# A change to a kernel

A Trainium2 kernel in Tile. Each change is traced through the code before it is run; then its result is given, and at the end why.

## The inputs

The reference program's inputs, by name, type and shape:

~~~text
x: float32 [8, 384, 32, 32]
L0_conv_norm_w: float32 [384]
L0_conv_in_proj_w: float32 [768, 384]
L0_conv_conv1d_w: float32 [384, 4]
L0_conv_conv1d_b: float32 [384]
L0_conv_x_proj_w: float32 [56, 384]
L0_conv_dt_proj_w: float32 [384, 24]
L0_conv_dt_proj_b: float32 [384]
L0_conv_A_log: float32 [384, 16]
L0_conv_D_param: float32 [384]
L0_conv_out_proj_w: float32 [384, 384]
L0_conv_scale_mod: float32 [1]
L0_conv_dw_w: float32 [384, 3, 3]
L0_conv_dw_b: float32 [384]
L0_conv_res_scale: float32 [1]
L1_attn_Wq: float32 [384, 64]
L1_attn_Wk: float32 [384, 64]
L1_attn_Wv: float32 [384, 384]
L1_ffn_c_fc_1: float32 [1536, 32]
L1_ffn_c_fc_2: float32 [1, 12]
L1_ffn_c_proj_1: float32 [32, 1536]
L1_ffn_c_proj_2: float32 [12, 1]
~~~

## The kernel

This version passes the check below.

~~~python
import math
from contextlib import ExitStack
import concourse.bass as bass
import concourse.tile as tile
from concourse import mybir
from concourse._compat import with_exitstack
from concourse.masks import make_causal_mask, make_identity
F32 = mybir.dt.float32
AF = mybir.ActivationFunctionType
ALU = mybir.AluOpType
AX = mybir.AxisListType
P = 128
HB = 512
STEPS = [(1, 1), (1, 0), (0, 0), (0, 1)]
POOL_C = (1, 4, 7)
TMP, SIDE = 5, 5
RUSH = 3.0
START, LATER = -40.0, -8.0
class _Op:
    __slots__ = (
        "eng", "call", "args", "kw", "due", "rush", "seq", "cost", "tail", "bytes", "table", "batch", "tiles", "rank",
        "succ", "left", "ready",
    )
class _Engine:
    def __init__(self, plan, name, real):
        self._plan, self._name, self._real = plan, name, real
    def __getattr__(self, method):
        def record(*args, **kw):
            self._plan.add(self._name, getattr(self._real, method), method, args, kw)
        return record
class Plan:
    SETS = {
        AF.Exp: "natural_log_exp_and_others", AF.Ln: "natural_log_exp_and_others",
        AF.Silu: "silu_and_others", AF.Tanh: "silu_and_others", AF.Gelu: "gelu_and_others",
    }
    SWITCH = 1.3
    SPARE = 99
    HURRY = 16.0
    PATIENCE = 3.0
    HOP = 0.15
    RATE = 260e3
    AHEAD = 9.0
    FAR = 1 << 24
    def __init__(self, nc, tc):
        self.nc, self.tc = nc, tc
        self.ops = []
        self.due = 0.0
        self.rush = 0.0
        self.slots = {}
        self.tags = [None]
        self.batch = None
        self.tensor = _Engine(self, "tensor", nc.tensor)
        self.vector = _Engine(self, "vector", nc.vector)
        self.scalar = _Engine(self, "scalar", nc.scalar)
        self.gpsimd = _Engine(self, "gpsimd", nc.gpsimd)
        self.sync = _Engine(self, "sync", nc.sync)
    def tile(self, pool, shape, tag, bufs=1):
        if tag not in self.slots:
            self.slots[tag] = [
                pool.tile(shape, F32, tag=f"{tag}{i}", name=f"{tag}_{i}") for i in range(bufs)
            ]
        like = self.slots[tag][0]
        pattern, size = [], 1
        for n in reversed(shape[1:]):
            pattern.insert(0, (size, n))
            size *= n
        pattern.insert(0, (like.ap[0][0], shape[0]))
        self.tags.append(tag)
        return bass.AP(like.tensor, like.offset + (len(self.tags) - 1) * self.FAR, pattern)
    def _bind(self, t):
        if not isinstance(t, bass.AP) or t.offset < self.FAR:
            return t
        tile, off = divmod(t.offset, self.FAR)
        return bass.AP(self.slots[self.tags[tile]][self.slot[tile]].tensor, off, t.ap)
    def add(self, eng, call, method, args, kw):
        op = _Op()
        op.eng, op.call, op.args, op.kw = eng, call, args, kw
        op.due, op.rush, op.seq = self.due, self.rush, len(self.ops)
        outs = [args[0]] + [v for k, v in kw.items() if k == "accum_out"]
        ins = [v for v in args[1:] if isinstance(v, bass.AP)]
        ins += [v for k, v in kw.items() if k != "accum_out" and isinstance(v, bass.AP)]
        op.tiles = [(t, True) for t in outs] + [(t, False) for t in ins]
        n = max(math.prod(t.shape[1:]) for t in (outs[0], ins[0]) if len(t.shape) > 1) if ins else 1
        op.tail, op.bytes = self.HOP, 0
        op.table, op.batch = None, self.batch
        if method == "dma_start":
            op.bytes = math.prod(outs[0].shape) * 4
            op.cost = 0.45 if eng == "sync" else 1.0
        elif eng == "tensor":
            once = kw.get("is_transpose") or method == "transpose"
            narrow = outs[0].shape[0] <= 32
            op.cost = (1.3 if once else 0.95 if narrow else 2.0) * max(n, 64) / 1e3
            op.tail += 0.2
        elif eng == "vector":
            scan = method == "tensor_tensor_scan"
            op.cost = 0.14 + (2.09 if scan else 1.04) * n / 1e3
            if method in ("tensor_copy", "bn_aggr"):
                op.cost = 0.16
        elif eng == "scalar":
            aps = sum(1 for k, v in kw.items() if k in ("scale", "bias") and isinstance(v, bass.AP))
            op.cost = 0.21 + 0.714 * n / 1e3 + 0.05 * aps + 0.2 * ("accum_out" in kw)
            if method == "activation":
                op.table = self.SETS.get(args[2])
        elif eng == "gpsimd":
            op.cost = (0.45 + 1.0 * n / 1e3) if len(ins) == 1 else (0.1 + 2.3 * n / 1e3)
        self.ops.append(op)
    def spread(self, gen, a, e):
        marks = [len(self.ops)]
        for _ in gen:
            marks.append(len(self.ops))
        if marks[-1] < len(self.ops):
            marks.append(len(self.ops))
        k = len(marks) - 1
        for i in range(k):
            for op in self.ops[marks[i] : marks[i + 1]]:
                op.due = a + (e - a) * i / k
    def _span(self, t):
        dims = list(t.ap)
        tile, off = divmod(t.offset, self.FAR)
        if t.space != bass.MemoryType.DRAM:
            off %= dims[0][0]
            dims = dims[1:]
        lo = off + sum(min(0, s * (c - 1)) for s, c in dims)
        hi = off + sum(max(0, s * (c - 1)) for s, c in dims) + 1
        return tile, lo, hi
    def _link(self):
        self.ops.sort(key=lambda op: (op.due, op.seq))
        seen, users = {}, {}
        for op in self.ops:
            op.succ, op.left, op.ready = [], 0, 0.0
        for i, op in enumerate(self.ops):
            op.seq = i
            rush = op.rush
            preds = set()
            mine = set()
            for t, write in op.tiles:
                name, lo, hi = self._span(t)
                if not name:
                    continue
                if name not in seen:
                    seen[name] = ([], [])
                    users[name] = 0
                elif self.tags[name] == "w":
                    rush = max(rush, self.HURRY)
                mine.add(name)
                writes, reads = seen[name]
                if t.space == bass.MemoryType.PSUM:
                    lo, hi, write = lo // HB * HB, -(-hi // HB) * HB, True
                preds.update(o for l, h, o in writes if l < hi and lo < h)
                if write:
                    preds.update(o for l, h, o in reads if l < hi and lo < h)
                    writes[:] = [w for w in writes if w[0] < lo or w[1] > hi]
                    reads[:] = [r for r in reads if r[0] < lo or r[1] > hi]
                    writes.append((lo, hi, op))
                else:
                    reads.append((lo, hi, op))
            op.rank = (op.due - rush, i)
            op.tiles = mine
            for name in mine:
                users[name] += 1
            preds.discard(op)
            op.left = len(preds)
            for o in preds:
                o.succ.append(op)
        return users
    def order(self):
        users = self._link()
        tag_of, last = self.tags, {}
        free = {tag: [(0.0, i) for i in range(len(ts))] for tag, ts in self.slots.items()}
        queue = {tag: [] for tag in self.slots}
        for name in users:
            queue[tag_of[name]].append(name)
        self.slot = {}
        engines = ("tensor", "vector", "scalar", "gpsimd", "sync")
        clock = dict.fromkeys(engines, 0.0)
        cand = {e: [op for op in self.ops if op.eng == e and not op.left] for e in engines}
        table, kept = None, 0.0
        drained = 0.0
        batches = {}
        for op in self.ops:
            if op.batch is not None and op.table is not None:
                batches[op.batch] = batches.get(op.batch, 0) + 1
        batch = None
        started = []
        total = len(self.ops)
        def at(op):
            t = op.ready
            for name in op.tiles:
                if name in self.slot:
                    continue
                tag = tag_of[name]
                if not free[tag] or (queue[tag][0] != name and len(free[tag]) < self.SPARE):
                    return None
                t = max(t, min(free[tag])[0])
            if op.table not in (None, table) and batches.get(batch):
                t = max(t, kept + self.PATIENCE)
            return t
        while len(started) < total:
            best = None
            for e in engines:
                ts = [(at(op), op) for op in cand[e]]
                ts = [(t, op) for t, op in ts if t is not None]
                if not ts:
                    continue
                now = max(clock[e], min(t for t, _ in ts))
                if best is None or now < best[0]:
                    best = (now, e, ts)
            assert best, "no instruction can start"
            now, e, ts = best
            op = min((op for t, op in ts if t <= now), key=lambda op: op.rank)
            cand[e].remove(op)
            for name in op.tiles:
                if name in self.slot:
                    continue
                tag = tag_of[name]
                self.slot[name] = min(free[tag])[1]
                free[tag].remove(min(free[tag]))
                queue[tag].remove(name)
            cost = op.cost
            if op.table is not None and op.table != table:
                cost += self.SWITCH
                table = op.table
            started.append((now, op))
            end = clock[e] = now + cost
            done = end + op.tail
            if op.bytes:
                drained = max(drained, end + 0.3) + op.bytes / self.RATE
                done = drained + 1.6
                clock[e] = max(end, drained - self.AHEAD)
            if op.table is not None:
                kept, batch = end, op.batch
                if batch is not None:
                    batches[batch] -= 1
            for name in op.tiles:
                users[name] -= 1
                last[name] = max(last.get(name, 0.0), done)
                if not users[name]:
                    free[tag_of[name]].append((last[name], self.slot[name]))
            for o in op.succ:
                o.left -= 1
                o.ready = max(o.ready, end if o.eng == e and not op.bytes else done)
                if not o.left:
                    cand[o.eng].append(o)
        self.started = started
        return [op for _, op in started]
    def issue(self):
        table = None
        with self.tc.manual_schedule():
            for op in self.order():
                if op.table is not None and op.table != table:
                    table = op.table
                    self.nc.scalar.preload_act_table_set(table)
                args = [self._bind(v) for v in op.args]
                op.call(*args, **{k: self._bind(v) for k, v in op.kw.items()})
@with_exitstack
def conv_attn_kernel(
    ctx: ExitStack,
    tc: tile.TileContext,
    x: bass.AP,
    in_wT: bass.AP,
    out_wT: bass.AP,
    xp_wT: bass.AP,
    dt_wT: bass.AP,
    conv1d_w: bass.AP,
    dw_w: bass.AP,
    a_log: bass.AP,
    vecs: bass.AP,
    row: bass.AP,
    wq: bass.AP,
    wk: bass.AP,
    wv: bass.AP,
    fc1: bass.AP,
    cp1T: bass.AP,
    rope: bass.AP,
    out: bass.AP,
):
    nc = tc.nc
    NB, C, H, W = x.shape
    L = H * W
    NC = C // P
    NS = a_log.shape[1]
    R = dt_wT.shape[0]
    NX = xp_wT.shape[1]
    NJ = cp1T.shape[1]
    NI = C // NJ
    NF = cp1T.shape[0] // P
    NG = P // NJ
    CG = 16
    NE = P // CG
    SG = NS // NE
    NQ = 4
    NU = C // (NQ * CG)
    NT = HB // P
    HR = HB // W
    const = ctx.enter_context(tc.tile_pool(name="const", bufs=1))
    l0 = ctx.enter_context(tc.tile_pool(name="l0", bufs=1))
    l1 = ctx.enter_context(tc.tile_pool(name="l1", bufs=1))
    dram = ctx.enter_context(tc.tile_pool(name="dram", bufs=1, space=bass.MemoryType.DRAM))
    ps_y = ctx.enter_context(tc.tile_pool(name="ps_y", bufs=1, space=bass.MemoryType.PSUM))
    ps_b = ctx.enter_context(tc.tile_pool(name="ps_b", bufs=1, space=bass.MemoryType.PSUM))
    ps_w = ctx.enter_context(tc.tile_pool(name="ps_w", bufs=1, space=bass.MemoryType.PSUM))
    rota = ["w"]
    def bank():
        rota.append(rota.pop(0))
        if rota[-1] == "w":
            return plan.tile(ps_w, [P, HB], "w", 2)
        return plan.tile(ps_b, [P, HB], rota[-1])
    xv = x.rearrange("b (cc p) h w -> b p cc (h w)", p=P)
    ov = out.rearrange("b (cc p) h w -> b cc p (h w)", p=P)
    plan = Plan(nc, tc)
    ident = const.tile([P, P], F32, name="ident")
    make_identity(nc, ident)
    ones = const.tile([P, P], F32, name="ones")
    nc.vector.memset(ones, 1.0)
    eps = const.tile([P, 2], F32, name="eps")
    nc.vector.memset(eps[:, 0:1], 1e-6)
    nc.vector.memset(eps[:, 1:2], 1e-5)
    cmask = const.tile([P, P], F32, name="cmask")
    make_causal_mask(nc, cmask, -1e30)
    def weight(shape, nm):
        return plan.tile(const, shape, nm)
    def load(src, shape, nm, eng=plan.sync):
        t = weight(shape, nm)
        eng.dma_start(t, src)
        return t
    plan.due = START
    vec = load(vecs, [P, 5, NC], "vec")
    v_norm, v_cb, v_dtb, v_d, v_dwb = (vec[:, i] for i in range(5))
    plan.due = START + 0.2
    win = load(in_wT[:, :C].rearrange("(cc p) e -> p cc e", p=P), [P, NC, C], "win")
    cw = load(conv1d_w.rearrange("(cc p) k -> p cc k", p=P), [P, NC, 4], "cw")
    xp = load(xp_wT.rearrange("(cc p) e -> p cc e", p=P), [P, NC, NX], "xp")
    dtw = load(dt_wT, [R, C], "dtw")
    xps = weight([P, NC, NX], "xps")
    plan.vector.tensor_copy(xps[:, :, :R], xp[:, :, :R])
    for w in range(2):
        cols = slice(R + w * NS, R + (w + 1) * NS)
        for cc in range(NC):
            plan.vector.tensor_copy(
                xps[:, cc, cols].rearrange("p (n g) -> p n g", g=SG),
                xp[:, cc, cols].rearrange("p (g n) -> p n g", g=SG),
            )
    nega = weight([P, C // CG, SG], "nega")
    logs = a_log.rearrange("(j c q) n -> j q c n", c=CG, q=NQ)
    for j in range(C // CG // NQ):
        for q in range(NQ):
            for g in range(SG):
                plan.gpsimd.dma_start(
                    nega[:, j * NQ + q, g : g + 1], logs[j, q, :, g * NE : (g + 1) * NE]
                )
    negf = nega.rearrange("p j g -> p (j g)")
    plan.scalar.activation(negf, negf, AF.Exp)
    plan.vector.tensor_scalar_mul(negf, negf, -1.0)
    ddiag = weight([P, NC, P], "ddiag")
    turn = "p (r q) -> p q r"
    for cc in range(NC):
        plan.gpsimd.tensor_scalar(
            ddiag[:, cc].rearrange("p (q r) -> p q r", q=NQ), ident.rearrange(turn, q=NQ),
            v_d[:, cc : cc + 1], None, ALU.mult,
        )
    held = weight([P, CG], "held")
    plan.vector.reduce_sum(held, ident.rearrange("p (c n) -> p c n", n=NE), axis=AX.X)
    sel = weight([P, 2, 2 * CG], "sel")
    plan.vector.memset(sel, 0.0)
    for i in range(2):
        plan.vector.tensor_copy(sel[:, i, i * CG : (i + 1) * CG], held)
    plan.due = LATER
    row_sb = load(row.to_broadcast([P, row.shape[1]]), [P, row.shape[1]], "row_sb")
    rs = row_sb[:, 1:2]
    c2 = row_sb[:, 2 : 2 + NI]
    cp2 = row_sb[:, 2 + NI : 2 + 2 * NI]
    gs = weight([P, 2], "gs")
    plan.vector.tensor_mul(gs[:, 0:1], row_sb[:, 0:1], rs)
    plan.vector.tensor_scalar_mul(gs[:, 1:2], rs, 0.5)
    gsc, hrs = gs[:, 0:1], gs[:, 1:2]
    dww = load(dw_w.rearrange("(cc p) kh kw -> p cc (kh kw)", p=P), [P, NC, 9], "dww")
    raw = plan.tile(l0, [P, NQ, HB], "hs", 5).rearrange("p q t -> p (q t)")[:, : NC * C]
    raw = raw.rearrange("p (cc e) -> p cc e", cc=NC)
    plan.sync.dma_start(raw, in_wT[:, C:].rearrange("(cc p) e -> p cc e", p=P))
    wz = weight([P, NC, C], "wz")
    for cc in range(NC):
        for m in range(NC):
            cols = slice(m * P, (m + 1) * P)
            plan.gpsimd.tensor_copy(
                wz[:, cc, cols].rearrange("p (q r) -> p q r", q=NQ),
                raw[:, cc, cols].rearrange(turn, q=NQ),
            )
    wout = weight([P, NC, C], "wout")
    for cc in range(NC):
        plan.sync.dma_start(
            wout[:, cc], out_wT[cc * P : (cc + 1) * P].rearrange("(r q) e -> q r e", q=NQ)
        )
    wvs = load(wv.rearrange("(cc p) e -> p cc e", p=P), [P, NC, C], "wvs")
    fc1s = load(fc1, [P, NF // NG, P], "fc1s")
    cp1s = load(cp1T.rearrange("(fc p) j -> p fc j", p=P), [P, NF, NJ], "cp1s")
    qk = []
    K = wq.shape[1]
    for nm, w in (("wqs", wq), ("wks", wk)):
        t = weight([P, NC, 2 * K], nm)
        plan.sync.dma_start(t[:, :, :K], w.rearrange("(cc p) k -> p cc k", p=P))
        pairs = t.rearrange("p cc (r i two) -> p cc r i two", r=2, two=2)
        for cc in range(NC):
            plan.vector.tensor_scalar_mul(pairs[:, cc, 1, :, 0], pairs[:, cc, 0, :, 1], -1.0)
            plan.vector.tensor_copy(pairs[:, cc, 1, :, 1], pairs[:, cc, 0, :, 0])
        qk.append(t)
    wqs, wks = qk
    sscale = 1.0 / K**0.5
    fold = weight([P, P], "fold")
    for i in range(2):
        plan.vector.tensor_add(fold[:, i * K : (i + 1) * K], ident[:, :K], ident[:, K:])
    every = weight([P, NJ], "every")
    plan.vector.tensor_add(every, ident[:, :NJ], ident[:, NJ : 2 * NJ])
    for g in range(2, NG):
        plan.vector.tensor_add(every, every, ident[:, g * NJ : (g + 1) * NJ])
    emat = weight([P, NJ, NI], "emat")
    plan.vector.tensor_mul(
        emat,
        every.unsqueeze(2).to_broadcast([P, NJ, NI]),
        cp2.unsqueeze(1).to_broadcast([P, NJ, NI]),
    )
    emat = emat.rearrange("p j i -> p (j i)")
    carry = weight([P, NU * SG, NQ], "carry")
    xn_t, u_t, z_t = {}, {}, {}
    def tmp():
        return plan.tile(l0, [P, HB], "tmp", TMP)
    def load_x(b, h):
        xt = [tmp() for _ in range(NC)]
        for cc in range(NC):
            plan.sync.dma_start(xt[cc], xv[b, :, cc, h * HB : (h + 1) * HB])
        return xt
    def norm_in(b, h):
        xt = load_x(b, h)
        yield
        if b not in xn_t:
            xn_t[b] = plan.tile(l0, [P, NC, L], "xn")
            u_t[b] = plan.tile(l0, [P, NC, L], "u")
        xn, u = xn_t[b], u_t[b]
        cols = slice(h * HB, (h + 1) * HB)
        ms = bank()
        for cc in range(NC):
            plan.scalar.square(xn[:, cc, cols], xt[cc])
            plan.tensor.matmul(ms, ones, xn[:, cc, cols], start=cc == 0, stop=cc == NC - 1)
        plan.scalar.activation(ms, ms, AF.Ln, bias=eps[:, 0:1], scale=1.0 / C)
        plan.scalar.activation(ms, ms, AF.Exp, scale=-0.5)
        for cc in range(NC):
            plan.vector.scalar_tensor_tensor(
                xn[:, cc, cols], xt[cc], v_norm[:, cc : cc + 1], ms, ALU.mult, ALU.mult
            )
        yield
        for m in range(NC):
            pu = bank()
            for cc in range(NC):
                plan.tensor.matmul(
                    pu, win[:, cc, m * P : (m + 1) * P], xn[:, cc, cols],
                    start=cc == 0, stop=cc == NC - 1,
                )
            plan.scalar.copy(u[:, m, cols], pu)
            yield
    sg_t = {}
    def conv(b, h):
        xn = xn_t[b]
        for cc in range(NC):
            img = xn[:, cc].rearrange("p (h w) -> p h w", w=W)
            cols = slice(h * HB, (h + 1) * HB)
            pc = bank()
            sv = pc.rearrange("p (h w) -> p h w", w=W)
            plan.scalar.activation(
                pc, xn[:, cc, cols], AF.Identity,
                bias=v_dwb[:, cc : cc + 1], scale=dww[:, cc, 4:5],
            )
            for k in (0, 1, 2, 3, 5, 6, 7, 8):
                dy, dx = k // 3 - 1, k % 3 - 1
                r0, r1 = max(h * HR, -dy), min((h + 1) * HR, H - dy)
                c0, c1 = max(0, -dx), min(W, W - dx)
                o = sv[:, r0 - h * HR : r1 - h * HR, c0:c1]
                plan.vector.scalar_tensor_tensor(
                    o, img[:, r0 + dy : r1 + dy, c0 + dx : c1 + dx],
                    dww[:, cc, k : k + 1], o, ALU.mult, ALU.add,
                )
            sg = sg_t[b, h, cc] = tmp()
            plan.scalar.copy(sg, pc)
            yield
    lx_t, zs_t = {}, {}
    def local(b, h):
        cols = slice(h * HB, (h + 1) * HB)
        lx = lx_t[b, h] = plan.tile(dram, [C, HB], "lx", 4)
        for cc in range(NC):
            xt = tmp()
            plan.sync.dma_start(xt, xv[b, :, cc, cols])
            sg = sg_t[b, h, cc]
            plan.scalar.activation(sg, sg, AF.Identity, bias=hrs, scale=hrs)
            plan.gpsimd.tensor_mul(sg, sg, xn_t[b][:, cc, cols])
            plan.gpsimd.tensor_add(xt, xt, sg)
            plan.sync.dma_start(lx[cc * P : (cc + 1) * P], xt)
            yield
    def gate(b, h):
        z = z_t[b, h] = plan.tile(l0, [P, NC, HB], "uc", 2)
        for m in range(NC):
            pz = bank()
            for cc in range(NC):
                plan.tensor.matmul(
                    pz, wz[:, cc, m * P : (m + 1) * P],
                    xn_t[b][:, cc, h * HB : (h + 1) * HB],
                    start=cc == 0, stop=cc == NC - 1,
                )
            plan.scalar.copy(z[:, m], pz)
            yield
    def keep_gate(b, h):
        zs = zs_t[b, h] = plan.tile(dram, [P, NC, HB], "zs", 4)
        plan.sync.dma_start(zs, z_t[b, h])
    uc_t, prep_t = {}, {}
    def conv_tokens(b, si):
        d, h = STEPS[si]
        t0 = h * HB
        u = u_t[b]
        uc = uc_t[b, si] = plan.tile(l0, [P, NC, HB], "uc", 2)
        for cc in range(NC):
            pc = bank()
            plan.scalar.activation(
                pc, u[:, cc, t0 : t0 + HB], AF.Identity,
                bias=v_cb[:, cc : cc + 1], scale=cw[:, cc, 3:4],
            )
            for k in (2, 1, 0):
                s = k - 3 if d == 0 else 3 - k
                a, e = max(t0, -s), min(t0 + HB, L - s)
                o = pc[:, a - t0 : e - t0]
                plan.vector.scalar_tensor_tensor(
                    o, u[:, cc, a + s : e + s], cw[:, cc, k : k + 1], o, ALU.mult, ALU.add
                )
            plan.scalar.copy(uc[:, cc], pc)
            yield
    def prepare(b, si):
        uc = uc_t[b, si]
        ud = plan.tile(dram, [C, HB], "ud", 8)
        for cc in range(NC):
            plan.sync.dma_start(ud[cc * P : (cc + 1) * P], uc[:, cc])
        px = bank()
        for cc in range(NC):
            plan.tensor.matmul(px[:NX], xps[:, cc], uc[:, cc], start=cc == 0, stop=cc == NC - 1)
        xd = plan.tile(l0, [NX, HB], "xd")
        plan.scalar.copy(xd, px[:NX])
        bd = plan.tile(dram, [2 * NS, HB], "bd", 8)
        plan.sync.dma_start(bd, xd[R:])
        yield
        kept = [plan.tile(dram, [NC * 2 * CG, NQ * HB], nm, 8) for nm in ("dd", "db")]
        for cc in range(NC):
            pd = bank()
            plan.tensor.matmul(pd, dtw[:, cc * P : (cc + 1) * P], xd[:R], start=True, stop=True)
            sp, dl = tmp(), tmp()
            bias = v_dtb[:, cc : cc + 1]
            plan.scalar.activation(sp, pd, AF.Abs, bias=bias)
            plan.scalar.activation(dl, pd, AF.Relu, bias=bias)
            plan.scalar.activation(sp, sp, AF.Exp, scale=-1.0)
            plan.scalar.activation(sp, sp, AF.Ln, bias=ones[:, 0:1])
            plan.gpsimd.tensor_add(dl, dl, sp)
            plan.gpsimd.tensor_mul(uc[:, cc], uc[:, cc], dl)
            for kd, t in zip(kept, (dl, uc[:, cc])):
                rows = kd[cc * 2 * CG : (cc + 1) * 2 * CG]
                plan.sync.dma_start(rows.rearrange("r (q t) -> (r q) t", q=NQ), t)
            yield
        prep_t[b, si] = (ud, bd, *kept)
    y_t = {}
    def side():
        return plan.tile(l0, [P, HB], "side", SIDE)
    def scan(b, si):
        d, h = STEPS[si]
        ud, bd, dd, db = prep_t[b, si]
        save, restore = si in (0, 2), si in (1, 3)
        n_u = NU * SG
        t0 = (4 * b + si) * n_u
        spread = {}
        for w, nm, bufs, due in ((0, "br", 2, t0 - 4.0), (1, "cr", 1, t0 - 1.5)):
            plan.due = due
            spread[nm] = plan.tile(l0, [P, SG, HB], nm, bufs)
            rows = bd[w * NS : (w + 1) * NS].rearrange("(n g) t -> n (g t)", g=SG)
            plan.sync.dma_start(
                spread[nm].rearrange("p g t -> p (g t)"),
                rows.unsqueeze(0).to_broadcast([CG, NE, SG * HB]),
            )
        br, cr = spread["br"], spread["cr"]
        cb = []
        for g in range(SG):
            plan.due = t0 + g - 0.3
            cb.append(plan.tile(ps_b, [P, HB], "cb", SG))
            plan.scalar.copy(cb[g], cr[:, g])
        for k in range(n_u):
            q, g = divmod(k, SG)
            cc, part = divmod(q, 2)
            t = t0 + k
            if g == 0:
                rows = slice(q * CG, (q + 1) * CG)
                wide = [CG, NE, NQ * HB]
                plan.due = t - 3.6
                du = plan.tile(l0, [P, NQ, HB], "hs", 5)
                plan.sync.dma_start(
                    du.rearrange("p q t -> p (q t)"), db[rows].unsqueeze(1).to_broadcast(wide)
                )
                plan.due = t - 3.4
                dl = []
                for i in range(0, NQ, 2):
                    dl.append(plan.tile(l0, [P, 2, HB], "dl", 3))
                    plan.sync.dma_start(
                        dl[-1].rearrange("p q t -> p (q t)"),
                        dd[rows, i * HB : (i + 2) * HB].unsqueeze(1).to_broadcast([CG, NE, 2 * HB]),
                    )
                if part == 0:
                    plan.due = t - 2.0
                    ut = side()
                    plan.sync.dma_start(ut, ud[cc * P : (cc + 1) * P])
                    if si >= 2:
                        y0 = side()
                        plan.sync.dma_start(y0, y_t[b, h, cc])
                    plan.due, plan.rush = t + 0.5, RUSH
                    y = plan.tile(ps_y, [P, HB], "y")
                    plan.tensor.matmul(y, ddiag[:, cc], ut, start=True, stop=False,
                                       skip_group_check=True)
                    if si >= 2:
                        plan.tensor.matmul(y, ident, y0, start=False, stop=False,
                                           skip_group_check=True)
                    plan.rush = 0.0
            plan.due = t - 1.5
            hs = du if g == SG - 1 else plan.tile(l0, [P, NQ, HB], "hs", 5)
            plan.gpsimd.tensor_mul(hs, du, br[:, g].unsqueeze(1).to_broadcast([P, NQ, HB]))
            for i in range(NQ):
                j = (2 * cc + part) * NQ + i
                plan.due = t + (-0.8, -0.6, -0.4, 0.01)[i]
                da = plan.tile(ps_b, [P, HB], "da", 3)
                plan.scalar.activation(da, dl[i // 2][:, i % 2], AF.Exp, scale=nega[:, j, g : g + 1])
                plan.due = t + 0.18 * i
                o, a = hs[:, i], da
                if d:
                    o, a = o[:, ::-1], a[:, ::-1]
                init = carry[:, k, i : i + 1] if restore else 0.0
                plan.vector.tensor_tensor_scan(o, a, o, init, ALU.mult, ALU.add)
            if save:
                plan.due, plan.rush = t + 0.6, RUSH
                plan.scalar.copy(carry[:, k], hs[:, :, 0 if d else HB - 1])
                plan.rush = 0.0
            plan.due = t + 0.7
            if k in POOL_C:
                plan.gpsimd.tensor_mul(hs, hs, cr[:, g].unsqueeze(1).to_broadcast([P, NQ, HB]))
            else:
                plan.vector.tensor_mul(hs, hs, cb[g].unsqueeze(1).to_broadcast([P, NQ, HB]))
            plan.due, plan.rush = t + 1.2, RUSH
            done = part == 1 and g == SG - 1
            for i in range(NQ):
                plan.tensor.matmul(
                    y[i * 2 * CG : (i + 1) * 2 * CG], sel[:, part], hs[:, i],
                    start=False, stop=done, skip_group_check=True,
                )
            plan.rush = 0.0
            if done:
                if si < 2:
                    plan.due, plan.rush = t + 1.25, RUSH
                    ys = side()
                    plan.scalar.copy(ys, y)
                    plan.rush = 0.0
                    y_t[b, h, cc] = plan.tile(dram, [P, HB], "yd", 8)
                    plan.sync.dma_start(y_t[b, h, cc], ys)
                else:
                    plan.due = t - 1.0
                    if cc == 0:
                        yz_t[b, h] = []
                    yz = side()
                    yz_t[b, h].append(yz)
                    plan.sync.dma_start(yz, zs_t[b, h][:, cc])
                    plan.due, plan.rush = t + 1.25, RUSH
                    plan.vector.scalar_tensor_tensor(yz, y, gsc, yz, ALU.mult, ALU.mult)
                    plan.rush = 0.0
    yz_t = {}
    def project(b, h, t1):
        yz = yz_t[b, h]
        lx = []
        for cc in range(NC):
            lx.append(tmp())
            plan.sync.dma_start(lx[cc], lx_t[b, h][cc * P : (cc + 1) * P])
        yield
        for i in range(NT):
            cols = slice(i * P, (i + 1) * P)
            po = bank()
            for cc in range(NC):
                plan.tensor.matmul(
                    po[:, :C], yz[cc][:, cols], wout[:, cc], start=cc == 0, stop=False,
                    skip_group_check=True,
                )
            for cc in range(NC):
                plan.tensor.matmul(
                    po[:, cc * P : (cc + 1) * P], lx[cc][:, cols], ident,
                    start=False, stop=cc == NC - 1, is_transpose=True, skip_group_check=True,
                )
            plan.scalar.copy(t1[:, h * NT + i], po[:, :C])
            yield
    def token_norm(t1, ti0):
        mv = plan.tile(l1, [P, NT, 2], "mv")
        for i in range(NT):
            st = plan.tile(l1, [P, nc.vector.BN_STATS_DIM], "st", 2)
            plan.vector.bn_stats(st, t1[:, ti0 + i])
            plan.vector.bn_aggr(mv[:, i], st)
        nrm = plan.tile(l1, [P, 2, NT], "nrm", 2)
        plan.scalar.activation(nrm[:, 0], mv[:, :, 1], AF.Ln, bias=eps[:, 1:2])
        plan.scalar.activation(nrm[:, 0], nrm[:, 0], AF.Exp, scale=-0.5)
        plan.gpsimd.tensor_scalar_mul(nrm[:, 1], mv[:, :, 0], -1.0)
        plan.gpsimd.tensor_mul(nrm[:, 1], nrm[:, 1], nrm[:, 0])
        return nrm
    def normed(t1, ti0, nrm, i):
        xt = plan.tile(l1, [P, C], "xt", 2)
        plan.scalar.activation(
            xt, t1[:, ti0 + i], AF.Identity,
            scale=nrm[:, 0, i : i + 1], bias=nrm[:, 1, i : i + 1],
        )
        return xt
    kv_t = {}
    def attention(b, hh, t1):
        if b not in kv_t:
            kv_t[b] = (
                plan.tile(l1, [P, L], "k"),
                plan.tile(l1, [P, L // P, C], "v"),
            )
        k_all, v_all = kv_t[b]
        half = slice(hh * HB, (hh + 1) * HB)
        nrm = token_norm(t1, hh * NT)
        yield
        xT = plan.tile(l1, [P, NG, HB], "gl")[:, :NC]
        for i in range(NT):
            xt = normed(t1, hh * NT, nrm, i)
            pt = bank()
            for cc in range(NC):
                plan.tensor.transpose(
                    pt[:, cc * P : (cc + 1) * P], xt[:, cc * P : (cc + 1) * P], ident
                )
            plan.scalar.copy(
                xT[:, :, i * P : (i + 1) * P],
                pt[:, :C].rearrange("p (cc t) -> p cc t", cc=NC),
            )
            yield
        cs = tmp()
        plan.sync.dma_start(cs, rope[:, half])
        def turned(w, nm):
            dst = plan.tile(l1, [P, HB], "q")
            pq = bank()
            for cc in range(NC):
                plan.tensor.matmul(pq, w[:, cc], xT[:, cc], start=cc == 0, stop=cc == NC - 1)
            plan.vector.tensor_mul(dst, pq, cs)
            return dst
        kp = turned(wks, "kp")
        yield
        pk = bank()
        plan.tensor.matmul(pk, fold, kp, start=True, stop=True)
        plan.scalar.copy(k_all[:, half], pk)
        yield
        q = turned(wqs, "q")
        yield
        for i in range(NT):
            pv = bank()
            for cc in range(NC):
                plan.tensor.matmul(
                    pv[:, :C], xT[:, cc, i * P : (i + 1) * P], wvs[:, cc],
                    start=cc == 0, stop=cc == NC - 1,
                )
            plan.scalar.copy(v_all[:, hh * NT + i], pv[:, :C])
            yield
        for i in range(NT):
            ti = hh * NT + i
            spans = [(s, min(s + HB, (ti + 1) * P)) for s in range(0, (ti + 1) * P, HB)]
            ng = len(spans)
            sm = plan.tile(l1, [P, 8], "sm", 2)
            scores = []
            for g, (s0, s1) in enumerate(spans):
                pg = bank()
                diag = g == ng - 1
                plan.tensor.matmul(
                    pg[:, : s1 - s0], q[:, i * P : (i + 1) * P], k_all[:, s0:s1],
                    start=True, stop=not diag,
                )
                if diag:
                    plan.tensor.matmul(
                        pg[:, s1 - s0 - P : s1 - s0], ident, cmask, start=False, stop=True
                    )
                plan.vector.reduce_max(sm[:, g : g + 1], pg[:, : s1 - s0], axis=AX.X)
                scores.append(pg)
            if ng == 2:
                plan.vector.reduce_max(sm[:, 3:4], sm[:, 0:2], axis=AX.X)
            top = sm[:, 3:4] if ng == 2 else sm[:, 0:1]
            plan.vector.tensor_scalar_mul(sm[:, 2:3], top, -sscale)
            pr = plan.tile(l1, [P, L], "p", 2)
            for g, (s0, s1) in enumerate(spans):
                plan.scalar.activation(
                    pr[:, s0:s1], scores[g][:, : s1 - s0], AF.Exp,
                    bias=sm[:, 2:3], scale=sscale, accum_out=sm[:, 4 + g : 5 + g],
                )
            yield
            total = sm[:, 4:5]
            if ng == 2:
                total = sm[:, 7:8]
                plan.vector.reduce_sum(total, sm[:, 4:6], axis=AX.X)
            plan.vector.reciprocal(sm[:, 6:7], total)
            pT = plan.tile(l1, [P, L], "p", 2)
            for s0, s1 in spans:
                pg = bank()
                for s in range(s0, s1, P):
                    plan.tensor.transpose(pg[:, s - s0 : s - s0 + P], pr[:, s : s + P], ident)
                plan.scalar.copy(pT[:, s0:s1], pg[:, : s1 - s0])
            yield
            pa = bank()
            for j in range(ti + 1):
                plan.tensor.matmul(
                    pa[:, :C], pT[:, j * P : (j + 1) * P], v_all[:, j],
                    start=j == 0, stop=j == ti,
                )
            plan.vector.scalar_tensor_tensor(
                t1[:, ti], pa[:, :C], sm[:, 6:7], t1[:, ti], ALU.mult, ALU.add
            )
            yield
    def feed_forward(b, hh, t1, direct=False):
        nrm = token_norm(t1, hh * NT)
        yield
        px = bank()
        for i in range(NT):
            xt = normed(t1, hh * NT, nrm, i).rearrange("p (j i) -> p j i", i=NI)
            plan.gpsimd.tensor_mul(xt, xt, c2.unsqueeze(1).to_broadcast([P, NJ, NI]))
            xr = plan.tile(l1, [P, NG + 1, NJ], "xr", 2)
            plan.vector.reduce_sum(xr[:, NG], xt, axis=AX.X)
            plan.gpsimd.tensor_copy(
                xr[:, :NG], xr[:, NG : NG + 1].to_broadcast([P, NG, NJ])
            )
            plan.tensor.transpose(
                px[:, i * P : (i + 1) * P], xr[:, :NG].rearrange("p g j -> p (g j)"), ident
            )
            yield
        xrT = plan.tile(l1, [P, HB], "q")
        plan.scalar.copy(xrT, px)
        po = bank()
        for f0 in range(0, NF, NG):
            gl = plan.tile(l1, [P, NG, HB], "gl")
            for g in range(NG):
                ph = bank()
                plan.tensor.matmul(
                    ph, fc1s[g * NJ : (g + 1) * NJ, f0 // NG], xrT[g * NJ : (g + 1) * NJ],
                    start=True, stop=True,
                )
                if direct:
                    plan.batch = ("gelu", b, hh)
                    plan.scalar.activation(gl[:, g], ph, AF.Gelu)
                    plan.batch = None
                else:
                    plan.scalar.copy(gl[:, g], ph)
                yield
            if not direct:
                glf = gl.rearrange("p g t -> p (g t)")
                plan.scalar.activation(glf, glf, AF.Gelu)
            for g in range(NG):
                plan.tensor.matmul(
                    po[g * NJ : (g + 1) * NJ], cp1s[:, f0 + g], gl[:, g],
                    start=f0 == 0, stop=f0 + NG >= NF, skip_group_check=True,
                )
            yield
        ob = plan.tile(l1, [P, HB], "q")
        plan.scalar.copy(ob, po)
        yield
        for cc in range(NC):
            pf = bank()
            plan.tensor.matmul(
                pf, emat[:, cc * P : (cc + 1) * P], ob, start=True, stop=False,
                skip_group_check=True,
            )
            for i in range(NT):
                plan.tensor.matmul(
                    pf[:, i * P : (i + 1) * P],
                    t1[:, hh * NT + i, cc * P : (cc + 1) * P], ident,
                    start=False, stop=i == NT - 1, is_transpose=True, skip_group_check=True,
                )
            os = tmp()
            plan.scalar.copy(os, pf)
            plan.sync.dma_start(ov[b, cc, :, hh * HB : (hh + 1) * HB], os)
            yield
    def activated(at, silus, tanhs=()):
        plan.due, plan.batch = at, ("silu", at)
        for t in silus:
            f = t.rearrange("p a b -> p (a b)")
            plan.scalar.activation(f, f, AF.Silu)
        for sg in tanhs:
            plan.scalar.activation(sg, sg, AF.Tanh, scale=0.5)
        plan.batch = None
    def local_branch(b, h, a, e):
        plan.spread(gate(b, h), a, a + 0.4 * (e - a))
        plan.spread(conv(b, h), a + 0.15 * (e - a), a + 0.85 * (e - a))
        m = a + 0.86 * (e - a)
        activated(m, [z_t[b, h]], [sg_t[b, h, cc] for cc in range(NC)])
        plan.due = m + 0.01
        keep_gate(b, h)
        plan.spread(local(b, h), m + 0.02, e)
    LAST = 12.0
    PER = 4 * NU * SG
    for b in range(NB):
        B = b * PER
        if b == 0:
            plan.spread(norm_in(b, 1), START + 0.1, START + 2)
            plan.spread(conv_tokens(b, 0), START + 2.1, START + 4)
            activated(START + 4, [uc_t[b, 0]])
            plan.spread(prepare(b, 0), START + 4.1, START + 6)
            plan.spread(norm_in(b, 0), START + 6.1, START + 8)
            plan.spread(conv_tokens(b, 1), START + 8.1, START + 10)
            activated(START + 10, [uc_t[b, 1]])
            plan.spread(prepare(b, 1), 1, 4)
            plan.spread(conv_tokens(b, 2), 4, 6)
            plan.spread(conv_tokens(b, 3), 6, 8)
            activated(8, [uc_t[b, 2], uc_t[b, 3]])
            plan.spread(prepare(b, 2), 8.1, 11)
            plan.spread(prepare(b, 3), 11, 14)
            local_branch(b, 0, 14, 20)
            local_branch(b, 1, 20, 25)
        else:
            first, rate = (25.0, 0.47) if b == 1 else (B - PER, 1.0)
            def at(v):
                return first + rate * v
            plan.spread(norm_in(b, 1), at(2), at(7))
            plan.spread(norm_in(b, 0), at(7), at(12))
            plan.spread(conv_tokens(b, 0), at(12), at(15))
            plan.spread(conv_tokens(b, 1), at(15), at(18))
            activated(at(18), [uc_t[b, 0], uc_t[b, 1]])
            plan.spread(prepare(b, 0), at(18.1), at(20))
            plan.spread(prepare(b, 1), at(20), at(23))
            plan.spread(conv_tokens(b, 2), at(23), at(26))
            plan.spread(conv_tokens(b, 3), at(26), at(29))
            activated(at(29), [uc_t[b, 2], uc_t[b, 3]])
            plan.spread(prepare(b, 2), at(29.1), at(31))
            plan.spread(prepare(b, 3), at(31), at(33))
            local_branch(b, 0, at(33), at(40))
            local_branch(b, 1, at(40), at(47))
        last = b == NB - 1
        t1 = plan.tile(l1, [P, L // P, C], "t1")
        for si, (d, h) in enumerate(STEPS):
            e = B + (si + 1) * NU * SG
            scan(b, si)
            if si >= 2:
                if last and si == 3:
                    rota[:] = ["w", "da", "cb", "w", "da", "cb", "da"]
                plan.rush = LAST if last else 0.0
                plan.spread(project(b, h, t1), e + 0.45, e + 2.4)
                plan.rush = 0.0
        if last:
            rota[:] = ["w"]
            plan.rush = LAST
            plan.spread(attention(b, 0, t1), B + 38.5, B + 40.5)
            plan.spread(feed_forward(b, 0, t1), B + 40.5, B + 43)
            plan.rush = 0.0
            rota[:] = ["w", "da", "cb", "w", "da", "cb", "da"]
            plan.spread(attention(b, 1, t1), B + 62, B + 74)
            plan.spread(feed_forward(b, 1, t1, True), B + 74, B + 83)
        else:
            late = (39, 54, 62, 74, 83) if b < NB - 2 else (39, 50, 56, 66, 72)
            plan.spread(attention(b, 0, t1), B + late[0], B + late[1])
            plan.spread(feed_forward(b, 0, t1), B + late[1], B + late[2])
            plan.spread(attention(b, 1, t1), B + late[2], B + late[3])
            plan.spread(feed_forward(b, 1, t1), B + late[3], B + late[4])
    plan.issue()
def _arrays(i):
    import numpy as np
    a = {k: np.asarray(v) for k, v in i.items()}
    C = a["x"].shape[1]
    L = a["x"].shape[2] * a["x"].shape[3]
    K = a["L1_attn_Wq"].shape[1]
    NJ = a["L1_ffn_c_fc_1"].shape[1]
    def channels(name):
        return a[name].reshape(-1, 128).T
    f32 = np.float32
    inv = f32(1.0) / f32(10000.0) ** (np.arange(0, K, 2, dtype=f32) / f32(K))
    ang = (np.arange(L, dtype=f32)[:, None] * inv).astype(f32)
    ang = np.repeat(ang, 2, axis=-1).T
    vecs = [channels(n) for n in (
        "L0_conv_norm_w", "L0_conv_conv1d_b", "L0_conv_dt_proj_b", "L0_conv_D_param", "L0_conv_dw_b",
    )]
    rows = [a[n].reshape(-1) for n in (
        "L0_conv_scale_mod", "L0_conv_res_scale", "L1_ffn_c_fc_2", "L1_ffn_c_proj_2",
    )]
    fc1 = a["L1_ffn_c_fc_1"].reshape(-1, 128 // NJ, 128, NJ).transpose(1, 3, 0, 2)
    return {
        "x": a["x"],
        "in_wT": a["L0_conv_in_proj_w"].T,
        "out_wT": a["L0_conv_out_proj_w"].T,
        "xp_wT": a["L0_conv_x_proj_w"].T,
        "dt_wT": a["L0_conv_dt_proj_w"].T,
        "conv1d_w": a["L0_conv_conv1d_w"],
        "dw_w": a["L0_conv_dw_w"],
        "a_log": a["L0_conv_A_log"],
        "vecs": np.stack(vecs, axis=1),
        "row": np.concatenate(rows)[None, :],
        "wq": a["L1_attn_Wq"],
        "wk": a["L1_attn_Wk"],
        "wv": a["L1_attn_Wv"],
        "fc1": fc1.reshape(128, -1, 128),
        "cp1T": a["L1_ffn_c_proj_1"].T,
        "rope": np.concatenate([np.cos(ang), np.sin(ang)], axis=0).astype(f32),
    }
def kernel(**inputs):
    import numpy as _np
    import concourse.bacc as _bacc
    import concourse.tile as _tile
    from concourse import mybir as _mybir
    from concourse.bass_utils import run_bass_kernel_spmd as _run
    nc = _bacc.Bacc("TRN2", target_bir_lowering=False, num_devices=1)
    arrays, args = {}, []
    for name, a in _arrays(inputs).items():
        a = _np.ascontiguousarray(a)
        arrays[f"in_{name}_dram"] = a
        args.append(
            nc.dram_tensor(
                f"in_{name}_dram", a.shape, _mybir.dt.from_np(a.dtype), kind="ExternalInput"
            ).ap()
        )
    args.append(
        nc.dram_tensor(
            "out_0_dram", inputs["x"].shape, _mybir.dt.float32, kind="ExternalOutput"
        ).ap()
    )
    with _tile.TileContext(nc) as tc:
        conv_attn_kernel(tc, *args)
    r = _run(nc, [arrays], core_ids=[0])
    return r.results[0]["out_0_dram"]
~~~

## The check

Each version is built for the chip and then run in the instruction-level simulator with its race detector on. The run must end, and the outputs must be finite and agree with the reference within bounds. A version can fail by a data race, a semaphore race, a deadlock, NaN or inf, wrong values, a read of memory that it has not written, or a refusal by the build. The simulator fills memory that was never written with NaN and refuses most reads of bytes that still belong to an earlier tile. Tile gives a tile its slot at its first write; tiles of one tag take their slots in the order in which the code first writes them, while other ready work may be reordered; a deadlock over slots is found when the kernel is built. The race detector takes semaphore waits and drains, with what follows from them, as order. Queue order serves between TensorE's matmuls and transposes, except in the row-tile case below; on another engine it does not order a compute instruction's write after an earlier compute instruction's read, whatever the distance. It also counts as data races, when nothing orders them, two engines on one PSUM bank and 32-partition quadrant, reads included; two matmuls from different row tiles of one tiling mode into one bank and quadrant; and two Pool instructions in which different Q7 cores both read or both write the same 16 partitions, the cores being counted from each operand's start partition. A wait on an engine's compute instruction covers its earlier compute instructions. Most reads of SBUF or PSUM bytes last written under another tensor's name are refused, padding included.

## Change 1, to the kernel above

~~~diff
--- before.py
+++ after.py
@@ -14,6 +14,7 @@
 STEPS = [(1, 1), (1, 0), (0, 0), (0, 1)]
 POOL_C = (1, 4, 7)
 TMP, SIDE = 5, 5
+REPS = 1
 RUSH = 3.0
 START, LATER = -40.0, -8.0
 class _Op:
@@ -328,7 +329,6 @@
     v_norm, v_cb, v_dtb, v_d, v_dwb = (vec[:, i] for i in range(5))
     plan.due = START + 0.2
     win = load(in_wT[:, :C].rearrange("(cc p) e -> p cc e", p=P), [P, NC, C], "win")
-    cw = load(conv1d_w.rearrange("(cc p) k -> p cc k", p=P), [P, NC, 4], "cw")
     xp = load(xp_wT.rearrange("(cc p) e -> p cc e", p=P), [P, NC, NX], "xp")
     dtw = load(dt_wT, [R, C], "dtw")
     xps = weight([P, NC, NX], "xps")
@@ -340,6 +340,27 @@
                 xps[:, cc, cols].rearrange("p (n g) -> p n g", g=SG),
                 xp[:, cc, cols].rearrange("p (g n) -> p n g", g=SG),
             )
+    KT = conv1d_w.shape[1]
+    BC = P // KT
+    cw = weight([P, 2, C // BC], "cw")
+    taps = conv1d_w.rearrange("(i c) k -> c k i", c=BC)
+    for k in range(KT):
+        plan.gpsimd.dma_start(cw[k::KT, 0], taps[:, k])
+        plan.gpsimd.dma_start(cw[k::KT, 1], taps[:, KT - 1 - k])
+    same = weight([P, BC], "same")
+    plan.vector.reduce_sum(same, ident.rearrange("p (c k) -> p c k", k=KT), axis=AX.X)
+    cwt = weight([P, 2, C // BC, BC], "cwt")
+    for d in (1, 0):
+        for i in range(C // BC):
+            plan.vector.tensor_scalar_mul(cwt[:, d, i], same, cw[:, d, i : i + 1])
+    UP = KT - 1
+    up = plan.tile(dram, [C, L + 2 * UP], "up")
+    none = weight([P, NC, UP], "none")
+    plan.vector.memset(none, 0.0)
+    for at in (0, L + UP):
+        plan.gpsimd.dma_start(
+            up[:, at : at + UP].rearrange("(cc p) t -> p cc t", p=P), none
+        )
     nega = weight([P, C // CG, SG], "nega")
     logs = a_log.rearrange("(j c q) n -> j q c n", c=CG, q=NQ)
     for j in range(C // CG // NQ):
@@ -420,7 +441,7 @@
     )
     emat = emat.rearrange("p j i -> p (j i)")
     carry = weight([P, NU * SG, NQ], "carry")
-    xn_t, u_t, z_t = {}, {}, {}
+    xn_t, z_t = {}, {}
     def tmp():
         return plan.tile(l0, [P, HB], "tmp", TMP)
     def load_x(b, h):
@@ -433,8 +454,7 @@
         yield
         if b not in xn_t:
             xn_t[b] = plan.tile(l0, [P, NC, L], "xn")
-            u_t[b] = plan.tile(l0, [P, NC, L], "u")
-        xn, u = xn_t[b], u_t[b]
+        xn = xn_t[b]
         cols = slice(h * HB, (h + 1) * HB)
         ms = bank()
         for cc in range(NC):
@@ -454,7 +474,9 @@
                     pu, win[:, cc, m * P : (m + 1) * P], xn[:, cc, cols],
                     start=cc == 0, stop=cc == NC - 1,
                 )
-            plan.scalar.copy(u[:, m, cols], pu)
+            u = tmp()
+            plan.scalar.copy(u, pu)
+            plan.sync.dma_start(up[m * P : (m + 1) * P, UP + h * HB : UP + (h + 1) * HB], u)
             yield
     sg_t = {}
     def conv(b, h):
@@ -509,25 +531,31 @@
         zs = zs_t[b, h] = plan.tile(dram, [P, NC, HB], "zs", 4)
         plan.sync.dma_start(zs, z_t[b, h])
     uc_t, prep_t = {}, {}
-    def conv_tokens(b, si):
-        d, h = STEPS[si]
-        t0 = h * HB
-        u = u_t[b]
-        uc = uc_t[b, si] = plan.tile(l0, [P, NC, HB], "uc", 2)
-        for cc in range(NC):
-            pc = bank()
-            plan.scalar.activation(
-                pc, u[:, cc, t0 : t0 + HB], AF.Identity,
-                bias=v_cb[:, cc : cc + 1], scale=cw[:, cc, 3:4],
-            )
-            for k in (2, 1, 0):
-                s = k - 3 if d == 0 else 3 - k
-                a, e = max(t0, -s), min(t0 + HB, L - s)
-                o = pc[:, a - t0 : e - t0]
-                plan.vector.scalar_tensor_tensor(
-                    o, u[:, cc, a + s : e + s], cw[:, cc, k : k + 1], o, ALU.mult, ALU.add
-                )
-            plan.scalar.copy(uc[:, cc], pc)
+    def conv_tokens(b, h, dirs):
+        a, e = (0 if 0 in dirs else UP), HB + (UP if 1 in dirs else 0)
+        for d in dirs:
+            uc_t[b, STEPS.index((d, h))] = plan.tile(l0, [P, NC, HB], "uc", 2)
+        for cc in range(NC):
+            rep = plan.tile(l0, [P, P // BC, HB + UP], "rep", REPS)
+            for i in range(P // BC):
+                row = up[cc * P + i * BC : cc * P + (i + 1) * BC]
+                src = bass.AP(
+                    row.tensor, row.offset + h * HB + a, [row.ap[0], (1, KT), (1, e - a)]
+                )
+                plan.sync.dma_start(rep[:, i, a:e], src)
+            yield
+            for d in dirs:
+                pc = bank()
+                for i in range(P // BC):
+                    plan.tensor.matmul(
+                        pc[i * BC : (i + 1) * BC], cwt[:, d, cc * (P // BC) + i],
+                        rep[:, i, d * UP : d * UP + HB],
+                        start=True, stop=True, skip_group_check=True,
+                    )
+                plan.scalar.activation(
+                    uc_t[b, STEPS.index((d, h))][:, cc], pc, AF.Identity,
+                    bias=v_cb[:, cc : cc + 1],
+                )
             yield
     def prepare(b, si):
         uc = uc_t[b, si]
@@ -634,7 +662,7 @@
                 plan.vector.tensor_tensor_scan(o, a, o, init, ALU.mult, ALU.add)
             if save:
                 plan.due, plan.rush = t + 0.6, RUSH
-                plan.scalar.copy(carry[:, k], hs[:, :, 0 if d else HB - 1])
+                plan.vector.tensor_copy(carry[:, k], hs[:, :, 0 if d else HB - 1])
                 plan.rush = 0.0
             plan.due = t + 0.7
             if k in POOL_C:
@@ -895,18 +923,17 @@
         B = b * PER
         if b == 0:
             plan.spread(norm_in(b, 1), START + 0.1, START + 2)
-            plan.spread(conv_tokens(b, 0), START + 2.1, START + 4)
+            plan.spread(conv_tokens(b, 1, (1,)), START + 2.1, START + 4)
             activated(START + 4, [uc_t[b, 0]])
             plan.spread(prepare(b, 0), START + 4.1, START + 6)
             plan.spread(norm_in(b, 0), START + 6.1, START + 8)
-            plan.spread(conv_tokens(b, 1), START + 8.1, START + 10)
-            activated(START + 10, [uc_t[b, 1]])
+            plan.spread(conv_tokens(b, 0, (1, 0)), START + 8.1, START + 10)
+            activated(START + 10, [uc_t[b, 1], uc_t[b, 2]])
             plan.spread(prepare(b, 1), 1, 4)
-            plan.spread(conv_tokens(b, 2), 4, 6)
-            plan.spread(conv_tokens(b, 3), 6, 8)
-            activated(8, [uc_t[b, 2], uc_t[b, 3]])
-            plan.spread(prepare(b, 2), 8.1, 11)
-            plan.spread(prepare(b, 3), 11, 14)
+            plan.spread(prepare(b, 2), 4, 7)
+            plan.spread(conv_tokens(b, 1, (0,)), 7, 10)
+            activated(10, [uc_t[b, 3]])
+            plan.spread(prepare(b, 3), 10.1, 14)
             local_branch(b, 0, 14, 20)
             local_branch(b, 1, 20, 25)
         else:
@@ -915,16 +942,14 @@
                 return first + rate * v
             plan.spread(norm_in(b, 1), at(2), at(7))
             plan.spread(norm_in(b, 0), at(7), at(12))
-            plan.spread(conv_tokens(b, 0), at(12), at(15))
-            plan.spread(conv_tokens(b, 1), at(15), at(18))
-            activated(at(18), [uc_t[b, 0], uc_t[b, 1]])
-            plan.spread(prepare(b, 0), at(18.1), at(20))
-            plan.spread(prepare(b, 1), at(20), at(23))
-            plan.spread(conv_tokens(b, 2), at(23), at(26))
-            plan.spread(conv_tokens(b, 3), at(26), at(29))
-            activated(at(29), [uc_t[b, 2], uc_t[b, 3]])
-            plan.spread(prepare(b, 2), at(29.1), at(31))
-            plan.spread(prepare(b, 3), at(31), at(33))
+            plan.spread(conv_tokens(b, 1, (1, 0)), at(12), at(16))
+            activated(at(16), [uc_t[b, 0], uc_t[b, 3]])
+            plan.spread(prepare(b, 0), at(16.1), at(19))
+            plan.spread(prepare(b, 3), at(19), at(22))
+            plan.spread(conv_tokens(b, 0, (1, 0)), at(22), at(26))
+            activated(at(26), [uc_t[b, 1], uc_t[b, 2]])
+            plan.spread(prepare(b, 1), at(26.1), at(29))
+            plan.spread(prepare(b, 2), at(29), at(32))
             local_branch(b, 0, at(33), at(40))
             local_branch(b, 1, at(40), at(47))
         last = b == NB - 1
~~~

### Trace

1. The diff in order.
- `REPS = 1`: slot count of the new tag "rep".
- The old `cw` load goes. The new `cw` [P, 2, C//BC] is filled by eight gpsimd DMAs over strided partitions. New: `same`, `cwt`, DRAM `up`, `none`.
- `u_t` goes; `norm_in` writes `u` through a "tmp" tile into `up`.
- `conv_tokens(b, h, dirs)` loads `rep` from `up` and uses matmuls into `pc`, with one activation into `uc`.
- The `carry` copy moves from scalar to vector.
- The schedule calls at the end are reordered by half and direction.

2. Shapes. With `KT` = 4, `BC` = 32. `cc, part = divmod(q, 2)` for q below `NU` = C/64 indexes `ddiag[:, cc]`, and `po[:, :C]` is one bank; C = 384 fits, with `NC` = 3. Then C//BC = 12, `cw` has 24 elements per partition, `cwt` is [128, 2, 12, 32], `rep` is [128, 4, 515] and `up` is [384, 1030]. `L` = 1024 from `STEPS`.

3. Does the tap algebra hold? `rep[(c k), i, t]` holds `up[c, h*512 + t + k]`, and `up` column j is u[j-3]. For d = 0, output t sums w[k]·u[t+k-3], as before. For d = 1 the slice starts at column 3, giving u[t+k] with tap `KT - 1 - k`, which is the old s = 3-k'. The last column is 512+3+511+3 = 1029 of 1030. For `dirs` (1,) at h = 1, columns from 515 on are read: half 1 and the right pad, both written by then. This closes by arithmetic.

4. Are the matmuls legal? The stationary operand `cwt[:, d, ...]` is 128 by 32 and the output lies at partitions 32i, which is a column tile on its own quadrant. Each uses `start=True` on its own quadrant, and the Trainium skill's PSUM page puts the zero region at bank × written quadrants, so the four do not clear one another. All 128 rows contract, so there are no separate row tiles. Closed.

5. Who writes `cw` before it is read, and does `Plan` see it? The writes are `plan.gpsimd.dma_start(cw[k::KT, 0], ...)` and `cw[k::KT, 1]`. The read is `tensor_scalar_mul(cwt[:, d, i], same, cw[:, d, i : i + 1])`. Order between recorded operations on one tile comes only from `_link`, through `_span`:
`off %= dims[0][0]` and `dims = dims[1:]`.
This takes the first step as one row. For `cw[:, ...]` that step is the row r (24 or more elements), so a read spans [12d+i, 12d+i+1). For `cw[k::KT, d]` the step is 4r and the offset is k·r + 12d; modulo 4r nothing is removed.
- k = 0, d = 1: span [12, 24). It meets the reads.
- k = 1, d = 1: span [r+12, r+24). It starts past 24 and meets no read.
- k = 2 and k = 3: spans at 2r+12 and 3r+12, likewise none.
So only the k = 0 write becomes a predecessor of the multiplies. Partitions 1, 2, 3 modulo 4 are unguarded in the plan.

6. Does the plan nevertheless emit those DMAs first? `order` needs running by hand. On gpsimd all eight are free at time 0, with the lowest rank there (due START+0.2, early seq), at cost 1.0 each. They start at 0, 1, ..., 7. Loop order is k outer, d inner: k=0 d=1 starts at 1, k=1 d=1 (the `cw[k::KT, 1]` line) at 3, k=2 d=1 at 5, k=3 d=1 at 7. The bound `drained - self.AHEAD` is negative early and cannot pull them sooner.

7. When may the d = 1 multiplies start? `ready` is `done` of the k=0 d=1 DMA. Up to time 1.0 the shared `drained` moves as follows: the first cw DMA gives about 1.30, `vec` 1.32, then two x loads of 262144 bytes (due START+0.1, ahead of `win`) give about 2.33 and 3.34. The second cw DMA ends at 2.0, so `drained` is about 3.35 and `done` about 4.95. The other operand, `same`, comes from `ident`, which has name 0 and no plan predecessor, so it is ready in well under a microsecond.

8. Is VectorE busy at 4.95? Before that it has only short work without predecessors: `same`, the `none` and `sel` memsets, `held`, `sel` copies, `fold`, `every`, each roughly 0.15 to 0.3, a few microseconds at most. The `xps` copies wait for `xp`, issued behind `win`, whose `done` is past 8; the norm products wait on square, matmul and a table switch. Loop `for d in (1, 0)` places the d = 1 multiplies first. They cost 0.14 + 1.04·32/1000, about 0.17 each, so twelve start between about 4.95 and 6.9. Copies of `xps` slipping between would add little, since the first multiply is already out.

9. The emitted order therefore has the first d = 1 multiply before the k=3 d=1 DMA (start 7), and likely before the k=2 one (start 5). `issue` calls the instructions in this list order under `manual_schedule`. For Tile the multiply is then a read with no earlier write on partitions 3 modulo 4, columns 12 to 23; the DMA becomes a later write that has to wait for that read. This is not a race between two unordered accesses: the read comes first in the program. A slow DMA or a fast one does not alter it.

10. Consequence. The multiply reads bytes of `cw` that no instruction has written, which the simulator holds as NaN. Through `cwt` at d = 1, every matmul sums across those partitions, so NaN would reach `uc`. The read itself is the first event.

11. Remaining places. `up` stays DRAM, where `_span` keeps all dimensions; writes and reads overlap conservatively, and the built `bass.AP` keeps `row.offset` with its tile number. The pads come from `none`, linked by name. The "uc" pair is requested as two tiles, both freed by their `prepare` before the next pair or `gate` comes in due order. `rep` with one slot waits for matmuls that read it; nothing holds it across batches. The `carry` copy on VectorE is a two-operand SBUF copy, and its link to later scans runs through full-row spans. These close.

12. Correction to step 8's weight: the margin for k=2 is only about 0.05, but for k=3 it is about 2, so the finding rests on k=3.

13. Forecast: the modulo in `_span` loses the dependence of the `cwt` multiplies on the partition-strided `cw` writes, and the plan places the d = 1 multiplies before the last of them. The first failure is a read of never-written memory; NaN onward is its follow-on.

Verdict before the run: it reads memory that it has not written, or goes out of bounds (chance of passing: 10 in 100).

### Result

The version read memory that it had not written, or went out of bounds.

~~~text
RuntimeError: Attempt to read data for sbuf tensor cw_0_95 (id: 15) accessed memory that's partially uninitialized
~~~

## Trying a fix

Step 5 found this fault, and step 9 the emitted order: `cw_0` is the one slot of tag "cw", and "partially uninitialized" fits a multiply emitted before the last `cw[k::KT, 1]` DMA. The suffix 95 and id 15 name only the tensor. `_span` needs the tile's row step.

~~~diff
--- before.py
+++ after.py
@@ -119,6 +119,6 @@
         dims = list(t.ap)
         tile, off = divmod(t.offset, self.FAR)
-        if t.space != bass.MemoryType.DRAM:
-            off %= dims[0][0]
+        if tile and t.space != bass.MemoryType.DRAM:
+            off %= self.slots[self.tags[tile]][0].ap[0][0]
             dims = dims[1:]
         lo = off + sum(min(0, s * (c - 1)) for s, c in dims)
~~~

With the row step of the slot, all four `cw[k::KT, 1]` writes span [12, 24), form a chain, and precede each d = 1 multiply; d = 0 spans [0, 12) likewise. Views stepping one row keep their spans, and unnamed tiles are skipped by `_link` as before. The chain adds no slots or bytes. The later `cwt` shifts the planned order, and the first run may have hidden a fault in `up`, `rep` or the matmuls; their arithmetic closes, so that weighs little. Chance of passing: 83 in 100.

The patched version passed the check.

The run confirms that the row step of the slot closes the fault and that it hid no second one that the check finds; the patched version was not run on a chip. It cures: every `cw` write now precedes the multiplies of its d in the plan. It gives up no part of the change; the chain among the four DMAs of one d orders only the plan's list. No other printed view of a planned tile steps partitions.

## Why change 1 failed

The rule comes from the code: `issue` emits instructions in the order of `order()`, so a read is sure to follow its writes only if `_link` made them predecessors, directly or through a chain as in the patched version. The modulus was harmless in the passing kernel, whose accesses to planned tiles stepped one row per partition.

A chip would be harmed (not run): the read precedes the write in the program, so `cwt` would get stale bytes.

The trace in hindsight. The decisive step is 5, which the result and the passing run bear out.

Step 8 is false in "Loop `for d in (1, 0)` places the d = 1 multiplies first". `order` takes ready operations: the d = 0 multiplies are ready near 2.91 (1.306 + 1.6), the d = 1 ones near 4.94. So d = 0 goes first, at about 0.17 each: its first multiplies start before the k = 2 DMA at 4, and all twelve before the k = 3 one at 6. The read that the simulator refused was therefore likely a d = 0 one. For the same reason step 8 is wrong that VectorE has "only short work without predecessors" before 4.95: the d = 0 multiplies run there and have the k = 0 DMA as predecessor. Step 12's k = 3 margin for d = 1 still stands, since 4.94 precedes 7.

Step 2's `divmod(q, 2)` and the bank fit hold for other C too.

The doubts closed in steps 3, 4 and 11 are supported by the patched version, which keeps those lines and passes.

To carry over. When a change first slices a tile with a partition step, as in `cw[k::KT, 0]`, check that hand-written dependency tracking takes the row size from the tile and not from the slice's own step.
